# A change to a kernel

A Trainium2 kernel in raw Bass. Each change is traced through the code before it is run; then its result is given, and at the end why.

## The inputs

From the reference program:

~~~python
kernel_name = 'mk_decoder_preln_d1_seqx_r8_8033e1'
~~~

The reference program's inputs, by name, type and shape:

~~~text
x: float32 [8, 256, 128]
ctx_1024: float32 [8, 1601, 128]
fside_BxS2_0: float32 [8, 1601]
L0_attn_WQ_w: float32 [128, 128]
L0_attn_WQ_b: float32 [128]
L0_attn_WK_w: float32 [128, 128]
L0_attn_WK_b: float32 [128]
L0_attn_WV_w: float32 [128, 128]
L0_attn_WV_b: float32 [128]
L0_attn_Wo_w: float32 [128, 128]
L0_attn_Wo_b: float32 [128]
L0_xattn_wq: float32 [128, 128]
L0_xattn_bq: float32 [128]
L0_xattn_wk: float32 [128, 128]
L0_xattn_bk: float32 [128]
L0_xattn_wv: float32 [128, 128]
L0_xattn_bv: float32 [128]
L0_xattn_wo: float32 [128, 128]
L0_xattn_bo: float32 [128]
L0_ffn_gate_w: float32 [8, 128]
L0_ffn_w_gate: float32 [8, 128, 256]
L0_ffn_w_up: float32 [8, 128, 256]
L0_ffn_w_down: float32 [8, 256, 128]
~~~

## The kernel

This version passes the check below. Parts that the changes do not touch are left out, as marked.

~~~python
from contextlib import ExitStack
import numpy as np
import concourse.bass as bass
from concourse import mybir
F32 = mybir.dt.float32
BF16 = mybir.dt.bfloat16
F32R = mybir.dt.float32r
ALU = mybir.AluOpType
ACT = mybir.ActivationFunctionType
AX = mybir.AxisListType
B, T, D, H = 8, 256, 128, 16
DK = D // H
S2 = 1601
E, F = 8, 256
N = B * T
P = 128
NT = N // P
TT = T // P
EPS = 1e-5
SCALE = DK ** -0.5
MASKED = -1e30
G = 4
GJ = 2 * G
KT = -(-S2 // P)
# ... lines 25 to 33 left out
Q_PART = [1, 1, 2, 2, 3, 1]
NPROD = len(K_PART)
PROWS = NPROD * DK
MP = 3
KROWS = MP + PROWS
HALF = P // 2
LOG_SHIFT = 20
CK = 512
NC = N // CK
CT = CK // P
def sems(nc, ctx, names):
    return [ctx.enter_context(nc.semaphore(n)) for n in names.split()]
class Context:
    STORES = NPROD + 1
    LOG_STEPS = 6
    def __init__(self, nc, ctx):
        def sb(name, shape, dt=F32):
            return ctx.enter_context(nc.sbuf_tensor("c_" + name, shape, dt))
        self.wk, self.wv, self.bk, self.bv = sb("wk", [D, D]), sb("wv", [D, D]), sb("bk", [D, 1]), sb("bv", [P, D])
        self.cx = [sb(f"ctx{i}", [D, S2]) for i in range(2)]
        self.keys, self.rest = sb("keys", [D, S2]), sb("rest", [D, S2])
# ... lines 55 to 63 left out
        self.ctx_in, self.stored = [in0, in1], [st0, st1]
    def load(self, sp, io, b, i):
        src = io["ctxT"][:, b * S2:(b + 1) * S2] if isinstance(b, int) else \
            io["ctxT"][:, bass.ds(b * S2, S2)]
        sp.dma_start(self.cx[i][:], src).then_inc(self.ctx_in[i], 16)
    def load_first(self, sp, io):
        for dst, src in ((self.wk, io["xwk"]), (self.bk, io["xbk"]), (self.wv, io["xwv"]),
                         (self.bv, io["xbv"])):
# ... lines 72 to 77 left out
        ready = {1: self.first, 2: self.second, 3: self.third}
# ... lines 79 to 85 left out
    def store_log(self, sp, scr):
        sp.wait_ge(self.log_steps, self.LOG_STEPS)
        for j in range(MP):
            sp.dma_start(scr["lw"][:, j, :, :],
                         self.lp[j][:].unsqueeze(1).broadcast_to([B, 2, S2]))\
              .then_inc(self.stored_log, 16)
# ... lines 92 to 163 left out
    def __init__(self, nc, ctx, tag, kb, qb):
        self.kb, self.qb = kb, qb
        self.stored = sems(nc, ctx, f"{tag}_stored0 {tag}_stored1")
        self.filled = ctx.enter_context(nc.semaphore(f"{tag}_filled"))
        self.loaded = sems(nc, ctx, " ".join(f"{tag}_load_in{i}" for i in range(len(kb))))
        self.fills = 2 * len(kb)
# ... lines 170 to 173 left out
def store_parts(sp, operands, early, late, stored, ready=((None, 0),) * 3):
    o = slice(early, N) if late else slice(0, early)
    for which, (sem, value) in enumerate(ready):
        if sem is not None:
            sp.wait_ge(sem, value)
        for dst, part, parts in operands:
# ... lines 180 to 183 left out
    toks = slice(b * T, (b + 1) * T) if isinstance(b, int) else bass.ds(b * T, T)
    sp.dma_start(stacks.kb[s][0:2 * PROWS, :, :],
                 scr["ks_self"][:, :, :, toks].rearrange("e r n t -> (e r) n t")).then_inc(stacks.loaded[s], 16)
    for par in range(2):
# ... lines 188 to 190 left out
def load_cross_keys(sp, scr, stacks, b, g):
    one = slice(b, b + 1) if isinstance(b, int) else bass.ds(b, 1)
    for par in range(2):
        sp.dma_start(stacks.kb[g][HALF * par:HALF * par + PROWS, :, :],
                     scr["ks"][one, DK * par:DK * (par + 1), :, 2 * g:2 * g + 2, :]
# ... lines 196 to 201 stand in the diff
        self.mv = ctx.enter_context(nc.sbuf_tensor(tag + "meanvar", [P, NT, 2], F32))
        self.rs = ctx.enter_context(nc.sbuf_tensor(tag + "rstd", [P, NT, 2], F32))
        self.eps = ctx.enter_context(nc.sbuf_tensor(tag + "eps", [P, 1], F32))
        self.counted, self.stats, self.rooted, self.ready, self.turned, self.out = sems(
            nc, ctx, " ".join(tag + n for n in "counted_s stats_s rooted_s ready_s turned_s out_s".split()))
def norm_stats(dve, nm, x, b):
    for n in range(TT):
        t = slice(TT * b + n, TT * b + n + 1) if isinstance(b, int) else bass.ds(b * TT + n, 1)
        dve.bn_stats(nm.st[:, t, :].rearrange("p t s -> p (t s)"),
                     x[:, t, :].rearrange("p t d -> p (t d)")).then_inc(nm.counted, 1)
def norm_aggregate(dve, nm, tiles):
    if tiles[0] == 0:
        dve.memset(nm.eps[:], EPS).then_inc(nm.stats, 1)
    dve.wait_ge(nm.counted, tiles[-1] + 1)
    for t in tiles:
        dve.bn_aggr(nm.mv[:, t, :], nm.st[:, t, :]).then_inc(nm.stats, 1)
EARLY_TILES, LAST_TILES = range(NT - TT), range(NT - TT, NT)
def norm_vector(dve, nm, x, xn, roots):
    dve.wait_ge(nm.rooted, roots)
    dve.reciprocal(nm.rs[:, :, 1], nm.rs[:, :, 0]).then_inc(nm.rooted, 1)
    dve.wait_ge(nm.rooted, roots + 1)
    for t in range(NT):
        dve.tensor_scalar(xn[:, t, :], x[:, t, :], nm.mv[:, t, 0:1], nm.rs[:, t, 1:2],
                          ALU.subtract, ALU.mult).then_inc(nm.ready, 1)
def norm_scalar_root(act, nm, tiles):
    act.wait_ge(nm.stats, 1 + tiles[-1] + 1)
    o = slice(tiles[0], tiles[-1] + 1)
    act.activation(nm.rs[:, o, 0], nm.mv[:, o, 1], ACT.Sqrt, bias=nm.eps[:]).then_inc(nm.rooted, 1)
def norm_scalar_out(act, nm, bank2, xnT, c):
    act.wait_ge(nm.turned, c + 1)
    act.copy(xnT[:, c * CK:(c + 1) * CK], bank2[c % 2]).then_inc(nm.out, 1)
def norm_tensor(pe, nm, xn, ident, bank2, c):
    pe.wait_ge(nm.ready, CT * (c + 1))
    if c >= 2:
        pe.wait_ge(nm.out, c - 1)
# ... lines 237 to 242 stand in the diff
        def sb(name, shape, dt=F32):
            return ctx.enter_context(nc.sbuf_tensor("p_" + name, shape, dt))
        names = ["q", "q_swap", "k", "k_swap"]
        w = {n: sb("w" + n, [D, D]) for n in names}
        bias = {n: sb("b" + n, [D, 1]) for n in names}
        wv, bv = sb("wv", [D, D]), sb("bv", [P, D])
        rot = {n: sb("rot" + n, [D, T]) for n in names}
        turned = [[sb(f"t{n}{i}", [D, CK]) for i in range(2)] for n in "qk"]
        part = [operands[0][1], operands[1][1]]
        rest = [sb(f"rest{n}", [D, CK]) for n in "qk"]
        mask32 = sb("mask32", [P, 2, P])
        nm = Norm(nc, ctx, "p_n_")
# ... lines 255 to 260 left out
        with nc.Block() as block:
# ... lines 262 to 338 left out
            def _(dve):
# ... lines 340 to 355 left out
                for c in range(NC):
# ... lines 357 to 373 left out
                    dve.tensor_tensor(
# ... lines 375 to 377 left out
                        .broadcast_to([P, CT, H, DK]), ALU.add).then_inc(drained, 1)
                    for i in range(2):
                        dve.wait_ge(first, 2 * c + i + 1)
                        if c:
# ... lines 382 to 392 stand in the diff
    pe.wait_ge(drained, use - 2)
    for n, t in enumerate(tiles):
        mm = pe.transpose(bank[:, n * P:(n + 1) * P], y[:, t, :], ident[:])
    mm.then_inc(filled, 1)
def tensor_output(pe, filled, drained, use, turned, tiles, bank, yT, wo):
    pe.wait_ge(drained, turned + 1)
    pe.wait_ge(drained, use - 2)
# ... lines 400 to 413 stand in the diff
                    bank[:, 0:len(tiles) * P].rearrange("p (t q) -> p t q", q=P)).then_inc(drained, 1)
def vector_output(dve, filled, drained, use, tiles, bank, x, b):
    n = len(tiles)
    part = x[:, TT * b + tiles[0]:TT * b + tiles[0] + n, :] if isinstance(b, int) else \
# ... lines 418 to 427 left out
def self_ring(u, first, last):
# ... lines 429 to 439 left out
    if u >= 5:
        jobs += [("context values", c) for c in ([0], [1, 2], [3])[u - 5]]
    if not last and u == 5:
        jobs.append(("maxima", 0))
# ... lines 444 to 455 stand in the diff
        kb, qb = stacks.kb, stacks.qb
# ... lines 457 to 459 left out
        nmax, nrest, zero = (sb(n, [P, 2, 2 * GJ]) for n in ("nmax", "nrest", "zero"))
        mparts = sb("mparts", [P, 2, MP, 2 * GJ], BF16)
        mrows = sb("mrows", [4 * MP * GJ, P], BF16)
        ub = [sb(f"u{i}", [P, T]) for i in range(2)]
        rec = [sb(f"rec{i}", [P, TT, 4]) for i in range(2)]
# ... lines 465 to 471 left out
        load_in = stacks.loaded
        values_in = sems(nc, ctx, "s_values_in0 s_values_in1")
        S = S4.rearrange("p (u c w) -> p u c w", u=2, c=2)
        MC = 2 * GJ * MP
        NL = 3
# ... lines 477 to 482 stand in the diff
                def load_values(b, s):
                    vsrc = v_all[:, TT * b:TT * (b + 1)] if isinstance(b, int) else \
                        v_all[:, bass.ds(b * TT, TT)]
                    sp.dma_start(vv[s][:].rearrange("p t h v -> p (t h v)"),
                                 vsrc.rearrange("p t h v -> p (t h v)")).then_inc(values_in[s], 16)
# ... lines 488 to 493 left out
                load_values(0, 0)
                store_parts(sp, operands, N // 2, 1, stacks.stored)
# ... lines 496 to 501 stand in the diff
                    if not first and not last:
                        sp.wait_ge(scored, SU * b)
                        load_self_operands(sp, scr, stacks, b + 1, 1 - s)
                        sp.wait_ge(valued, SU * b)
                        load_values(b + 1, 1 - s)
# ... lines 507 to 523 stand in the diff
                    par, qt, gj, cnt = self_banks()[a]
# ... lines 525 to 562 left out
                def batch(b, s, half, first, last):
                    n0, rb = b * SU, (SA + 1 + CH if first else SA + 1 + SRING - 3)
                    use, k = base(b, first), 0
                    for u in range(SU):
# ... lines 567 to 586 left out
                        for kind, a in self_ring(u, first, last):
# ... lines 588 to 594 left out
                            elif kind == "context keys":
                                context.tensor_keys(pe, filled, drained, use + k, ring[r], s, half, a)
# ... lines 597 to 606 stand in the diff
                            else:
                                tensor_output(pe, filled, drained, use + k, turned, a, ring[r],
                                              yT, wo)
                            k += 1
                        if u == 1:
                            pe.wait_ge(values_in[s], (half + 1) * 16)
                        if u > 0:
                            values(n0 + u - 1, u - 1, s, None if first and u == 1 else b * G + (u - 1) // 2)
# ... lines 615 to 625 stand in the diff
                    act.wait_ge(valued, gn * 2 + 2)
                    if wait:
                        act.wait_ge(normed, gn - 1)
                    act.copy(ub[group % 2][:], U[:, 0:T]).then_inc(evac, 1)
                def batch(b, s, half, first, last):
                    for u in range(SU):
# ... lines 632 to 643 left out
                        if u == 4:
# ... lines 645 to 651 stand in the diff
                    pool.wait_ge(drained, use)
                    pool.tensor_tensor(mparts[:, :, 0, :], nmax[:], zero[:], ALU.add).then_inc(msplit, 1)
# ... lines 654 to 661 left out
                pool.memset(zero[:], 0.0).then_inc(set_up, 1)
                pool.tensor_tensor(x[:], x[:], bo[:].unsqueeze(1).broadcast_to([P, NT, D]), ALU.add)\
                    .then_inc(biased, 1)
                pool.wait_ge(set_up, 1)
                split(0, SA)
# ... lines 667 to 684 stand in the diff
                    par, qt, gj, cnt = self_banks()[a]
# ... lines 686 to 703 left out
                def batch(b, s, half, first, last):
                    use, rb, k = base(b, first), (SA + 1 + CH if first else SA + 1 + SRING - 3), 0
                    for u in range(SU):
                        for kind, a in self_ring(u, first, last):
# ... lines 708 to 712 left out
                            elif kind == "context keys":
                                context.vector_keys(dve, filled, drained, use + k, ring[r], a, b, first)
# ... lines 715 to 814 stand in the diff
def cross_banks():
# ... lines 816 to 832 left out
    if kt in (5, 7) and g == 0 and not first:
# ... lines 834 to 837 left out
def cross_uses(first, last):
    return sum(len(cross_ring(g, kt, first, last)) for g in range(G) for kt in range(KT))
def over_batches(eng, batch):
    batch(0, True, False)
# ... lines 842 to 848 stand in the diff
            return ctx.enter_context(nc.sbuf_tensor("x_" + name, shape, dt))
        kb, qb = stacks.kb, stacks.qb
        vv = [sb(f"v{i}", [P, KT, 4, VW]) for i in range(G)]
# ... lines 852 to 854 left out
        nmax, nrest, zero = (sb(n, [P, 2, 2 * TT]) for n in ("nmax", "nrest", "zero"))
        mparts = sb("mparts", [P, 2, MP, 2 * TT], BF16)
        mrows = sb("mrows", [4 * MP * TT, P], BF16)
        ub = [sb(f"u{i}", [P, T]) for i in range(2)]
        rec = [sb(f"rec{i}", [P, TT, 4]) for i in range(2)]
        y = sb("y", [P, TT, D])
        yT = sb("yT", [D, TT, P])
        (w_in, set_up, filled, drained, maxed, scored, exped, valued, evac, normed, msplit) = sems(
# ... lines 863 to 872 stand in the diff
        assert UM % 3 == 0
# ... lines 874 to 877 left out
        AFTER = PRO + U0 + (B - 2) * UM + UL
# ... lines 879 to 919 stand in the diff
                                    maxima_rows(n, (g + 1) % G)
                                n = n + 1
                over_batches(sp, batch)
            @block.tensor
            def _(pe):
                def scores_rows(use, r, g, a, wait):
# ... lines 926 to 939 left out
                    mm.then_inc(filled, 1)
                def turn_maxima(use, r, groups):
                    pe.wait_ge(msplit, groups * 4)
                    pe.wait_ge(drained, use - 2)
# ... lines 944 to 951 stand in the diff
                    for par in range(2):
                        for j in range(2):
                            t = 2 * j + par
                            mm = pe.matmul(U[32 * t:32 * t + VW, 0:T], vv[g][0:m, kt, t, :],
# ... lines 956 to 979 left out
                def batch(b, first, last):
                    use, k = base(b, first), 0
                    for g in range(G):
                        for kt in range(KT):
# ... lines 984 to 988 left out
                            for kind, a in jobs:
# ... lines 990 to 992 left out
                                if a == 0:
                                    pe.wait_ge(load_in[(g + ahead) % G],
# ... lines 995 to 997 left out
                            if tail and u + 1 < UNITS:
# ... lines 999 to 1007 stand in the diff
                                    continue
                                elif kind == "maxima":
# ... lines 1010 to 1018 left out
                                else:
                                    tensor_output(pe, filled, drained, use + k, turned, a, ring[r],
                                                  yT, wo)
# ... lines 1022 to 1028 stand in the diff
                tensor_turn(pe, filled, drained, n, AFTER, range(TT), ring[n % 3], y, ident)
                tensor_output(pe, filled, drained, n + 1, n, range(TT), ring[(n + 1) % 3], yT, wo)
            @block.scalar
            def _(act):
# ... lines 1033 to 1138 left out
class Experts:
    def __init__(self, nc, ctx):
        def sb(name, shape):
            return ctx.enter_context(nc.sbuf_tensor("e_" + name, shape, F32))
        self.wr, self.rank = sb("wr", [D, E]), sb("rank", [P, E])
        self.wg, self.wu, self.wd = sb("wg", [D, E, F]), sb("wu", [D, E, F]), sb("wd", [P, E, FT, D])
        self.w_in, = sems(nc, ctx, "e_w_in")
    def load(self, sp, io):
        for dst, src in ((self.wr, io["wr"]), (self.rank, io["rank"]), (self.wg, io["wg"]),
                         (self.wu, io["wu"]), (self.wd, io["wd"])):
            sp.dma_start(dst[:], src).then_inc(self.w_in, 16)
    def self_stacks(self):
        keys = self.wd[:].rearrange("p e f d -> p (e f d)").bitcast(BF16)
        queries = [w[:].rearrange("p e f -> p (e f)").bitcast(BF16) for w in (self.wg, self.wu)]
        return ([keys[:, i * GJ * T:(i + 1) * GJ * T].rearrange("p (n t) -> p n t", n=GJ) for i in range(2)],
                [q[:, 0:2 * GJ * T].rearrange("p (c n t) -> p c n t", c=2, n=GJ) for q in queries])
def expert_stage(nc, io, banks, x, xn, xnT, ident, out, nm, experts):
    with ExitStack() as ctx:
        def sb(name, shape, dt=F32):
            return ctx.enter_context(nc.sbuf_tensor("e_" + name, shape, dt))
        wr, rank, wg, wu, wd, w_in = (experts.wr, experts.rank, experts.wg, experts.wu, experts.wd,
                                      experts.w_in)
# ... lines 1161 to 1181 left out
            def _(sp):
                def store(c):
                    sp.wait_ge(added, (c + 1) * E * CT)
                    dst = out[c * CK:(c + 1) * CK, :] if isinstance(c, int) else out[bass.ds(c * CK, CK), :]
                    sp.dma_start(dst.rearrange("(t p) d -> p t d", p=P), tiles(res, c))\
                      .then_inc(stored_out, 16)
                with sp.Fori(0, NC) as c:
                    store(c)
                sp.wait_ge(stored_out, 16 * NC)
# ... lines 1191 to 1228 left out
                def piece(c, first):
                    for e in range(E):
                        for f in range(FT):
                            hidden_units(c, FT * e + f, first)
                        if e > 0:
                            down(c, e - 1, first)
                        elif not first:
                            down(c - 1, E - 1, False)
# ... lines 1237 to 1360 left out
def decoder_layer(nc, io, out):
    with ExitStack() as ctx:
        def sb(name, shape, dt=F32):
            return ctx.enter_context(nc.sbuf_tensor(name, shape, dt))
        def scratch(name, shape, dt):
            return nc.dram_tensor(name, shape, dt, kind="Internal").ap()
        scr = {
# ... lines 1368 to 1372 left out
            "qs_self": scratch("scr_qs_self", [2 * DK, NPROD, GJ, N], BF16),
        }
        x, xn, xnT = sb("x", [P, NT, D]), sb("xn", [P, NT, D]), sb("xnT", [D, N])
# ... lines 1376 to 1382 stand in the diff
        ring = [ctx.enter_context(nc.psum_tensor(f"ring{i}", [P, 512], F32)) for i in range(3)]
# ... lines 1384 to 1390 stand in the diff
                [held.enter_context(nc.sbuf_tensor(f"x_q{i}", [P, 2, T], BF16)) for i in range(G)])
            lent = [k[:].rearrange("p j k -> p (j k)")[:, 0:N] for k in cross_stacks.kb] + \
# ... lines 1393 to 1408 stand in the diff
    perm = np.array([(4 * g + 2 * j + par) * DK + d
                     for par in range(2) for d in range(DK) for g in range(G) for j in range(2)])
    swap = np.array([(e // DK) * DK + (e % DK + DK // 2) % DK for e in perm])
# ... lines 1412 to 1447 left out
    arrays, io = {}, {}
# ... lines 1449 to 1451 left out
        io[name] = nc.dram_tensor(f"in_{name}", a.shape, mybir.dt.from_np(a.dtype),
                                  kind="ExternalInput").ap()
# ... lines 1454 to 1457 left out
~~~

## The check

Each version is built for the chip and then run in the instruction-level simulator with its race detector on. The run must end, and the outputs must be finite and agree with the reference within bounds. A version can fail by a data race, a semaphore race, a deadlock, NaN or inf, wrong values, a read of memory that it has not written, or a refusal by the build. The simulator fills memory that was never written with NaN and refuses most reads of bytes that still belong to an earlier tile.

## Change 1, to the kernel above

~~~diff
--- before.py
+++ after.py
@@ -196,6 +196,12 @@
                      .rearrange("o d r j k -> (o d r) j k")).then_inc(stacks.loaded[g], 16)
         sp.dma_start(stacks.kb[g][HALF * par + PROWS:HALF * par + KROWS, :, :],
                      scr["lw"][one].rearrange("o m j k -> (o m) j k")).then_inc(stacks.loaded[g], 16)
+def load_cross_queries(sp, scr, stacks, b, g):
+    toks = slice(b * T, (b + 1) * T) if isinstance(b, int) else bass.ds(b * T, T)
+    for par in range(2):
+        sp.dma_start(stacks.qb[g][HALF * par:HALF * par + PROWS, :, :],
+                     scr["qs"][DK * par:DK * (par + 1), :, 2 * g:2 * g + 2, toks]
+                     .rearrange("d r n t -> (d r) n t")).then_inc(stacks.loaded[g], 16)
 class Norm:
     def __init__(self, nc, ctx, tag):
         self.st = ctx.enter_context(nc.sbuf_tensor(tag + "stats", [P, NT, 6], F32))
@@ -237,6 +243,88 @@
     for t in range(CT):
         mm = pe.transpose(bank2[c % 2][:, t * P:(t + 1) * P], xn[:, CT * c + t, :], ident[:])
     mm.then_inc(nm.turned, 1)
+class Queries:
+    def __init__(self, nc, ctx, xn, xnT):
+        def sb(name, shape, dt=F32):
+            return ctx.enter_context(nc.sbuf_tensor("q_" + name, shape, dt))
+        self.w, self.b, self.sb, self.bo = sb("w", [D, D]), sb("b", [D, 1]), sb("sb", [D, 1]), sb("bo", [P, D])
+        self.st, self.mv, self.rs = sb("stats", [P, TT, 6]), sb("meanvar", [P, TT, 2]), sb("rstd", [P, TT])
+        self.xn = xn[:, 0:TT, :]
+        self.part = [xn[:, TT + j, :].bitcast(BF16) for j in range(3)]
+        self.xnT, self.whole, self.rest, self.zero = (xnT[:, j * T:(j + 1) * T] for j in range(4))
+        self.var, self.eps, self.power = (sb(n, [P, TT]) for n in ("var", "eps", "power"))
+        (self.w_in, self.scaled, self.counted, self.stats, self.shifted, self.seen, self.seen_out,
+         self.seen_stats, self.rooted, self.ready, self.cleared, self.split, self.biased) = sems(
+            nc, ctx, "q_w_in q_scaled q_counted q_stats q_shifted q_seen q_seen_out q_seen_stats q_rooted "
+                     "q_ready q_cleared q_split q_biased")
+    def tile(self, x, c, n):
+        t = slice(TT * c + n, TT * c + n + 1) if isinstance(c, int) else bass.ds(c * TT + n, 1)
+        return x[:, t, :].rearrange("p t d -> p (t d)")
+    def load(self, sp, io):
+        for dst, src in ((self.w, io["xwq"]), (self.b, io["xbq"]), (self.bo, io["xbo"])):
+            sp.dma_start(dst[:], src).then_inc(self.w_in, 16)
+    def store(self, sp, scr, stored, c):
+        toks = slice(c * T, (c + 1) * T) if isinstance(c, int) else bass.ds(c * T, T)
+        sp.wait_ge(self.split, c * 4 + 4)
+        for r in range(NPROD):
+            sp.dma_start(scr["qs"][:, r, :, toks], self.part[Q_PART[r] - 1]).then_inc(stored, 16)
+    def vector_scale(self, dve):
+        dve.wait_ge(self.w_in, 48)
+        dve.tensor_scalar(self.sb[:], self.b[:], SCALE, None, ALU.mult).then_inc(self.scaled, 1)
+        dve.wait_ge(self.scaled, 1)
+    def vector_stats(self, dve, x, c):
+        dve.sem_inc(self.seen_out, 1)
+        for n in range(TT):
+            dve.bn_stats(self.st[:, n, :], self.tile(x, c, n)).then_inc(self.counted, 1)
+        dve.wait_ge(self.counted, c * TT + TT)
+        dve.sem_inc(self.seen_stats, 1)
+        for n in range(TT):
+            dve.bn_aggr(self.mv[:, n, :], self.st[:, n, :]).then_inc(self.stats, 1)
+    def vector_norm(self, dve, x, c):
+        dve.wait_ge(self.rooted, c + 1)
+        for n in range(TT):
+            dve.tensor_scalar(self.xn[:, n, :], self.tile(x, c, n), self.mv[:, n, 0:1], self.rs[:, n:n + 1],
+                              ALU.subtract, ALU.mult).then_inc(self.ready, 1)
+    def vector_turned(self, dve, bank):
+        return dve.tensor_copy(self.xnT, bank[:, T:2 * T])
+    def vector_whole(self, dve, bank, c):
+        if not isinstance(c, int) or c > 0:
+            dve.wait_ge(self.split, c * 4)
+        return dve.tensor_scalar(self.whole, bank[:, T:2 * T], SCALE, self.sb[:], ALU.mult, ALU.add)
+    def tensor_turn(self, pe, bank, c, ident):
+        pe.wait_ge(self.ready, c * TT + TT)
+        for n in range(TT):
+            mm = pe.transpose(bank[:, T + n * P:T + (n + 1) * P], self.xn[:, n, :], ident[:])
+        return mm
+    def tensor_project(self, pe, drained, turned, bank):
+        pe.wait_ge(drained, turned + 1)
+        return pe.matmul(bank[:, T:2 * T], self.w[:], self.xnT, start=True, stop=True)
+    def pool_clear(self, pool):
+        for tile, value in ((self.zero, 0.0), (self.eps[:], EPS), (self.power[:], -0.5)):
+            pool.memset(tile, value).then_inc(self.cleared, 1)
+        pool.wait_ge(self.cleared, 3)
+    def pool_root(self, pool, c):
+        pool.wait_ge(self.stats, c * TT + TT)
+        pool.tensor_tensor(self.var[:], self.mv[:, :, 1], self.eps[:], ALU.add).then_inc(self.shifted, 1)
+        pool.wait_ge(self.shifted, c + 1)
+        pool.tensor_tensor(self.rs[:], self.var[:], self.power[:], ALU.pow).then_inc(self.rooted, 1)
+    def pool_split(self, pool, drained, use, stored, c):
+        if not isinstance(c, int) or c > 0:
+            pool.wait_ge(stored, c * (16 * NPROD))
+        pool.wait_ge(drained, use + 1)
+        pool.tensor_tensor(self.part[0], self.whole, self.zero, ALU.add).then_inc(self.split, 1)
+        pool.wait_ge(self.split, c * 4 + 1)
+        pool.tensor_tensor(self.rest, self.whole, self.part[0], ALU.subtract).then_inc(self.split, 1)
+        pool.wait_ge(self.split, c * 4 + 2)
+        pool.tensor_tensor(self.part[1], self.rest, self.zero, ALU.add).then_inc(self.split, 1)
+        pool.wait_ge(self.split, c * 4 + 3)
+        pool.tensor_tensor(self.part[2], self.rest, self.part[1], ALU.subtract).then_inc(self.split, 1)
+    def pool_bias(self, pool, x, c):
+        tiles = x[:, TT * c:TT * (c + 1), :] if isinstance(c, int) else x[:, bass.ds(c * TT, TT), :]
+        pool.wait_ge(self.ready, c * TT + TT)
+        pool.sem_inc(self.seen, 1)
+        pool.tensor_tensor(tiles, tiles, self.bo[:].unsqueeze(1).broadcast_to([P, TT, D]), ALU.add)\
+            .then_inc(self.biased, 1)
 def self_projection_stage(nc, io, scr, banks, x, xn, xnT, v_all, bo, U, stacks, operands, mask,
                           ident, identb, context):
     with ExitStack() as ctx:
@@ -382,11 +470,13 @@
                             dve.wait_ge(third, 2 * (c - 1) + i + 1)
                         dve.tensor_tensor(rest[i][:], turned[i][0][:], part[i][0][:, o], ALU.subtract)\
                            .then_inc(rest_s, 1)
-def tensor_sums(pe, filled, evac, drained, use, bank, u, groups, ident):
+def tensor_sums(pe, filled, evac, drained, use, bank, u, groups, ident, beside=None):
     pe.wait_ge(evac, groups)
     pe.wait_ge(drained, use - 2)
     for t in range(TT):
         mm = pe.transpose(bank[:, t * P:(t + 1) * P], u[:, t * P:(t + 1) * P], ident[:])
+    if beside is not None:
+        mm = beside(bank)
     mm.then_inc(filled, 1)
 def tensor_turn(pe, filled, drained, use, last_sums, tiles, bank, y, ident):
     pe.wait_ge(drained, last_sums + 1)
@@ -400,14 +490,16 @@
     for n, t in enumerate(tiles):
         mm = pe.matmul(bank[:, n * D:(n + 1) * D], yT[:, t, :], wo[:], start=True, stop=True)
     mm.then_inc(filled, 1)
-def vector_sums(dve, filled, normed, drained, use, group, g, bank, rec, y):
+def vector_sums(dve, filled, normed, drained, use, group, g, bank, rec, y, beside=None):
     sums = bank[:, 0:TT * P].rearrange("p (q h c) -> p q h c", q=TT, h=4)
     dve.wait_ge(filled, use + 1)
     dve.reciprocal(rec[:], sums[:, :, :, DK]).then_inc(normed, 1)
     dve.wait_ge(normed, group + 1)
-    dve.tensor_tensor(y[:, :, 4 * DK * g:4 * DK * (g + 1)].rearrange("p q (h d) -> p q h d", h=4),
-                      sums[:, :, :, 0:DK], rec[:].unsqueeze(3).broadcast_to([P, TT, 4, DK]),
-                      ALU.mult).then_inc(drained, 1)
+    ins = dve.tensor_tensor(y[:, :, 4 * DK * g:4 * DK * (g + 1)].rearrange("p q (h d) -> p q h d", h=4),
+                            sums[:, :, :, 0:DK], rec[:].unsqueeze(3).broadcast_to([P, TT, 4, DK]), ALU.mult)
+    if beside is not None:
+        ins = beside(bank)
+    ins.then_inc(drained, 1)
 def vector_turn(dve, filled, drained, use, tiles, bank, yT):
     dve.wait_ge(filled, use + 1)
     dve.tensor_copy(yT[:, tiles[0]:tiles[-1] + 1, :],
@@ -444,12 +536,16 @@
     return jobs
 def over_pairs(eng, batch):
     batch(0, 0, 0, True, False)
-    with eng.Fori(0, B // 2 - 1) as i:
-        batch(i * 2 + 1, 1, i, False, False)
+    batch(1, 1, 0, False, False)
+    with eng.Fori(0, B // 2 - 2) as i:
         batch(i * 2 + 2, 0, i + 1, False, False)
+        batch(i * 2 + 3, 1, i + 1, False, False)
+    batch(B - 2, 0, B // 2 - 1, False, False)
     batch(B - 1, 1, B // 2 - 1, False, True)
+def third_on(b):
+    return not isinstance(b, int) or b >= 2
 def self_attention_stage(nc, io, scr, ring, S4, U, x, v_all, bo, stacks, operands, mask, next_stacks,
-                         ident, identb, context, next_norm):
+                         ident, identb, context, queries):
     with ExitStack() as ctx:
         def sb(name, shape, dt=F32):
             return ctx.enter_context(nc.sbuf_tensor("s_" + name, shape, dt))
@@ -477,6 +573,8 @@
         def base(b, first):
             return SA + 1 + CH if first else (b - 1) * SRING + SA + 1 + SRING - 3
         AFTER = base(B - 1, False) + SRING - SA - 1
+        TURNED = 6
+        q_stored = next_stacks.stored[0]
         with nc.Block() as block:
             @block.sync
             def _(sp):
@@ -496,6 +594,7 @@
                 load_self_operands(sp, scr, stacks, 1, 1)
                 load_values(1, 1)
                 sp.dma_start(wo[:], io["swo"]).then_inc(wo_in, 16)
+                queries.load(sp, io)
                 maxima_rows(SA, 0)
                 sp.wait_ge(stacks.stored[1], 16 * 2 * NPROD)
                 def batch(b, s, half, first, last):
@@ -507,17 +606,28 @@
                         context.load(sp, io, b + 1, 1 - s)
                     if not first:
                         context.store(sp, scr, b - 1, 1 - s, drained, base(b, False))
+                    if isinstance(b, int) and b == 1:
+                        context.store_log(sp, scr)
                     if last:
-                        context.store_log(sp, scr)
                         sp.wait_ge(next_stacks.filled, next_stacks.fills)
+                        sp.wait_ge(context.stored[0], 2 * 16 * context.STORES)
+                        sp.wait_ge(context.stored_log, 16 * MP)
+                        sp.wait_ge(q_stored, 16 * NPROD * (B - 3))
+                        for g in range(G):
+                            load_cross_keys(sp, scr, next_stacks, 0, g)
+                            load_cross_queries(sp, scr, next_stacks, 0, g)
                     n = base(b, first)
                     for u in range(SU):
                         for kind, a in self_ring(u, first, last):
                             if kind == "maxima":
                                 maxima_rows(n, 1 - s)
                             n = n + 1
+                    if third_on(b):
+                        queries.store(sp, scr, q_stored, b - 2)
                 over_pairs(sp, batch)
                 context.store(sp, scr, B - 1, 1, drained, AFTER)
+                for c in (B - 2, B - 1):
+                    queries.store(sp, scr, q_stored, c)
             @block.tensor
             def _(pe):
                 def scores_rows(use, r, s, a, wait):
@@ -597,10 +707,17 @@
                             elif kind == "context values":
                                 context.tensor_values(pe, filled, drained, use + k, ring[r], s, a)
                             elif kind == "sums":
+                                beside = None
                                 if u == 1:
                                     last_sums = use + k
+                                    if third_on(b):
+                                        def beside(bank, use=use + k):
+                                            return queries.tensor_project(pe, drained, use - TURNED, bank)
+                                elif u == 7 and not first:
+                                    def beside(bank):
+                                        return queries.tensor_turn(pe, bank, b - 1, ident)
                                 tensor_sums(pe, filled, evac, drained, use + k, ring[r], ub[a % 2],
-                                            b * G + a + 1 - (G if u == 1 else 0), ident)
+                                            b * G + a + 1 - (G if u == 1 else 0), ident, beside)
                             elif kind == "turn":
                                 turned = use + k
                                 tensor_turn(pe, filled, drained, use + k, last_sums, a, ring[r], y, ident)
@@ -615,11 +732,15 @@
                 pe.wait_ge(wo_in, 16)
                 over_pairs(pe, batch)
                 values(B * SU - 1, SU - 1, 1, None)
-                tensor_sums(pe, filled, evac, drained, AFTER, ring[AFTER % 3],
-                            ub[(G - 1) % 2], B * G, ident)
+                tensor_sums(pe, filled, evac, drained, AFTER, ring[AFTER % 3], ub[(G - 1) % 2], B * G, ident,
+                            lambda bank: queries.tensor_project(pe, drained, AFTER - 2, bank))
                 n = AFTER + 1
                 tensor_turn(pe, filled, drained, n, AFTER, range(TT), ring[n % 3], y, ident)
                 tensor_output(pe, filled, drained, n + 1, n, range(TT), ring[(n + 1) % 3], yT, wo)
+                pe.wait_ge(drained, n)
+                queries.tensor_turn(pe, ring[(n + 2) % 3], B - 1, ident).then_inc(filled, 1)
+                pe.wait_ge(drained, n + 1)
+                queries.tensor_project(pe, drained, n + 2, ring[(n + 3) % 3]).then_inc(filled, 1)
             @block.scalar
             def _(act):
                 def evacuate(group, gn, wait):
@@ -645,7 +766,6 @@
                             context.scalar_second(act, s, b)
                 over_pairs(act, batch)
                 evacuate(G - 1, B * G - 1, True)
-                norm_scalar_root(act, next_norm, EARLY_TILES)
             @block.gpsimd
             def _(pool):
                 def split(b, use):
@@ -667,18 +787,31 @@
                 for half in range(2):
                     pool.wait_ge(stacks.stored[half], 16 * 2 * NPROD)
                 next_stacks.fill(pool, range(G - 1), 1.0)
+                queries.pool_clear(pool)
                 def batch(b, s, half, first, last):
                     context.pool_rest(pool, s, b, first)
                     n = base(b, first)
                     for u in range(SU):
                         for kind, a in self_ring(u, first, last):
+                            if kind == "sums" and u == 1:
+                                projected = n
                             n = n + 1
                             if kind == "scores" and a == SA - 1:
                                 split(b + 1, n)
                     if first:
                         next_stacks.fill(pool, [G - 1], 1.0)
+                    else:
+                        queries.pool_root(pool, b - 1)
+                    if third_on(b):
+                        queries.pool_split(pool, drained, projected, q_stored, b - 2)
                     context.pool_third(pool, s, b)
+                    if not first:
+                        queries.pool_bias(pool, x, b - 1)
                 over_pairs(pool, batch)
+                queries.pool_split(pool, drained, AFTER, q_stored, B - 2)
+                queries.pool_root(pool, B - 1)
+                queries.pool_split(pool, drained, AFTER + 4, q_stored, B - 1)
+                queries.pool_bias(pool, x, B - 1)
             @block.vector
             def _(dve):
                 def row_max(use, r, a):
@@ -715,100 +848,42 @@
                             elif kind == "context values":
                                 context.vector_values(dve, filled, drained, use + k, ring[r], s, half, a)
                             elif kind == "sums":
+                                beside = None
+                                if u == 1 and third_on(b):
+                                    def beside(bank):
+                                        return queries.vector_whole(dve, bank, b - 2)
+                                elif u == 7 and not first:
+                                    def beside(bank):
+                                        return queries.vector_turned(dve, bank)
                                 vector_sums(dve, filled, normed, drained, use + k,
-                                            b * G + a - (G if u == 1 else 0), a, ring[r], rec[a % 2], y)
+                                            b * G + a - (G if u == 1 else 0), a, ring[r], rec[a % 2], y,
+                                            beside)
                             elif kind == "turn":
                                 vector_turn(dve, filled, drained, use + k, a, ring[r], yT)
                             else:
                                 vector_output(dve, filled, drained, use + k, a, ring[r], x, b - 1)
                                 done = use + k + 1
                             k += 1
+                        if u == 5 and not first:
+                            dve.wait_ge(drained, done)
+                            queries.vector_stats(dve, x, b - 1)
                         if u == 6 and not first:
-                            dve.wait_ge(drained, done)
-                            norm_stats(dve, next_norm, x, b - 1)
-                            if last:
-                                norm_aggregate(dve, next_norm, EARLY_TILES)
+                            queries.vector_norm(dve, x, b - 1)
                 dve.wait_ge(biased, 1)
+                queries.vector_scale(dve)
                 over_pairs(dve, batch)
                 vector_sums(dve, filled, normed, drained, AFTER, B * G - 1, G - 1, ring[AFTER % 3],
-                            rec[(G - 1) % 2], y)
+                            rec[(G - 1) % 2], y, lambda bank: queries.vector_whole(dve, bank, B - 2))
                 n = AFTER + 1
                 vector_turn(dve, filled, drained, n, range(TT), ring[n % 3], yT)
                 vector_output(dve, filled, drained, n + 1, range(TT), ring[(n + 1) % 3], x, B - 1)
                 dve.wait_ge(drained, n + 2)
-                norm_stats(dve, next_norm, x, B - 1)
-def query_stage(nc, io, scr, banks, x, xn, xnT, stacks, operands, ident, nm, context):
-    with ExitStack() as ctx:
-        def sb(name, shape, dt=F32):
-            return ctx.enter_context(nc.sbuf_tensor("q_" + name, shape, dt))
-        w, bias, sbias, bo = sb("w", [D, D]), sb("b", [D, 1]), sb("sb", [D, 1]), sb("bo", [P, D])
-        whole = sb("whole", [D, N])
-        part = operands[0][1]
-        rest = [sb(f"rest{i}", [D, CK]) for i in range(NC)]
-        def piece(c):
-            return slice(c * CK, (c + 1) * CK)
-        (w_in, scaled, proj, first, whole_s, rest_s, second, third, biased) = sems(
-            nc, ctx, "q_w_in q_scaled q_proj q_first q_whole q_rest q_second q_third q_biased")
-        with nc.Block() as block:
-            @block.sync
-            def _(sp):
-                for dst, src in ((w, io["xwq"]), (bias, io["xbq"]), (bo, io["xbo"])):
-                    sp.dma_start(dst[:], src).then_inc(w_in, 16)
-                sp.wait_ge(context.stored[0], 2 * 16 * context.STORES)
-                sp.wait_ge(context.stored_log, 16 * MP)
-                for g in range(G):
-                    load_cross_keys(sp, scr, stacks, 0, g)
-                store_parts(sp, operands, CK, 0, stacks.stored, [(n, 1) for n in (first, second, third)])
-            @block.tensor
-            def _(pe):
-                norm_tensor(pe, nm, xn, ident, banks[5:7], 0)
-                for c in range(NC):
-                    if c + 1 < NC:
-                        norm_tensor(pe, nm, xn, ident, banks[5:7], c + 1)
-                    if c == 0:
-                        pe.wait_ge(w_in, 48)
-                    pe.wait_ge(nm.out, c + 1)
-                    pe.matmul(banks[c], w[:], xnT[:, c * CK:(c + 1) * CK],
-                              start=True, stop=True).then_inc(proj, 1)
-            @block.scalar
-            def _(act):
-                norm_scalar_root(act, nm, LAST_TILES)
-                norm_scalar_out(act, nm, banks[5:7], xnT, 0)
-                for c in range(NC + 1):
-                    if c + 1 < NC:
-                        norm_scalar_out(act, nm, banks[5:7], xnT, c + 1)
-                    if c < NC:
-                        act.wait_ge(whole_s, c + 1)
-                        act.copy(part[0][:, piece(c)], whole[:, piece(c)]).then_inc(first, 1)
-                    if c > 0:
-                        act.wait_ge(rest_s, c)
-                        act.copy(part[1][:, piece(c - 1)], rest[c - 1][:]).then_inc(second, 1)
-            @block.gpsimd
-            def _(pool):
-                pool.wait_ge(nm.ready, NT)
-                pool.wait_ge(w_in, 48)
-                pool.tensor_tensor(x[:], x[:], bo[:].unsqueeze(1).broadcast_to([P, NT, D]), ALU.add)\
-                    .then_inc(biased, 1)
-            @block.vector
-            def _(dve):
-                norm_aggregate(dve, nm, LAST_TILES)
-                norm_vector(dve, nm, x, xn, 2)
-                dve.wait_ge(w_in, 48)
-                dve.tensor_scalar(sbias[:], bias[:], SCALE, None, ALU.mult).then_inc(scaled, 1)
-                dve.wait_ge(scaled, 1)
-                for c in range(NC + 2):
-                    if c < NC:
-                        dve.wait_ge(proj, c + 1)
-                        dve.tensor_scalar(whole[:, piece(c)], banks[c], SCALE, sbias[:], ALU.mult, ALU.add)\
-                           .then_inc(whole_s, 1)
-                    if 0 < c <= NC:
-                        dve.wait_ge(first, c)
-                        dve.tensor_tensor(rest[c - 1][:], whole[:, piece(c - 1)],
-                                          part[0][:, piece(c - 1)], ALU.subtract).then_inc(rest_s, 1)
-                    if c > 1:
-                        dve.wait_ge(second, c - 1)
-                        dve.tensor_tensor(part[2][:, piece(c - 2)], rest[c - 2][:],
-                                          part[1][:, piece(c - 2)], ALU.subtract).then_inc(third, 1)
+                queries.vector_stats(dve, x, B - 1)
+                queries.vector_norm(dve, x, B - 1)
+                dve.wait_ge(filled, n + 3)
+                queries.vector_turned(dve, ring[(n + 2) % 3]).then_inc(drained, 1)
+                dve.wait_ge(filled, n + 4)
+                queries.vector_whole(dve, ring[(n + 3) % 3], B - 1).then_inc(drained, 1)
 XA = 2 * 2 * TT * RC + 2
 NG = B * G
 EARLY = 8
@@ -842,7 +917,7 @@
     with eng.Fori(1, B - 1) as b:
         batch(b, False, False)
     batch(B - 1, False, True)
-def cross_attention_stage(nc, io, scr, ring, S4, U, x, stacks, operands, ident, identb, context, next_norm,
+def cross_attention_stage(nc, io, scr, ring, S4, U, x, stacks, ident, identb, context, next_norm,
                           experts):
     with ExitStack() as ctx:
         def sb(name, shape, dt=F32):
@@ -863,10 +938,11 @@
             nc, ctx, "x_w_in x_set_up x_ring_filled x_ring_drained x_maxed x_scored x_exped x_valued "
                      "x_evac x_normed x_msplit")
         m_in = sems(nc, ctx, "x_max_in0 x_max_in1 x_max_in2 x_max_in3")
+        values_in = sems(nc, ctx, "x_values_in0 x_values_in1 x_values_in2 x_values_in3")
         load_in = stacks.loaded
         S = S4.rearrange("p (u c w) -> p u c w", u=2, c=2)
         MC = 2 * TT * MP
-        NL = 7
+        NL = 6
         UNITS = G * KT
         PRO = XA + 1 + EARLY
         U0, UM, UL = cross_uses(True, False), cross_uses(False, False), cross_uses(False, True)
@@ -879,41 +955,33 @@
         with nc.Block() as block:
             @block.sync
             def _(sp):
-                for i in range(2):
-                    sp.wait_ge(context.stored[i], 16 * context.STORES * (B // 2 + 1))
-                sp.wait_ge(context.stored_log, 16 * MP)
-                def load(b, g):
+                def load_values(b, g):
                     one = slice(b, b + 1) if isinstance(b, int) else bass.ds(b, 1)
-                    toks = slice(b * T, (b + 1) * T) if isinstance(b, int) else bass.ds(b * T, T)
-                    for par in range(2):
-                        sp.dma_start(qb[g][HALF * par:HALF * par + PROWS, :, :],
-                                     scr["qs"][DK * par:DK * (par + 1), :, 2 * g:2 * g + 2, toks]
-                                     .rearrange("d r n t -> (d r) n t"))\
-                          .then_inc(load_in[g], 16)
                     sp.dma_start(vv[g][:].rearrange("p t h v -> p (t h v)"),
                                  scr["v"][one, :, g * KT * 4 * VW:(g + 1) * KT * 4 * VW]
-                                 .rearrange("o p v -> (o p) v")).then_inc(load_in[g], 16)
+                                 .rearrange("o p v -> (o p) v")).then_inc(values_in[g], 16)
                 def maxima_rows(use, g):
                     sp.wait_ge(drained, use + 1)
                     for par in range(2):
                         row = HALF * par + KROWS
                         sp.dma_start(qb[g][row:row + MP, :, :].rearrange("p j q -> p (j q)"),
                                      mrows[MC * par:MC * (par + 1), :]).then_inc(m_in[g], 16)
-                sp.wait_ge(stacks.stored[0], 16 * NPROD)
                 for g in range(G):
-                    load(0, g)
-                store_parts(sp, operands, CK, 1, stacks.stored)
+                    load_values(0, g)
                 sp.dma_start(wo[:], io["xwo"]).then_inc(w_in, 16)
                 maxima_rows(XA, 0)
                 experts.load(sp, io)
-                sp.wait_ge(stacks.stored[1], 16 * NPROD)
+                for i in range(2):
+                    sp.wait_ge(context.stored[i], 16 * context.STORES * (B // 2 + 1))
+                sp.wait_ge(stacks.stored[0], 16 * NPROD * B)
                 def batch(b, first, last):
                     n = base(b, first)
                     for g in range(G):
                         if not (first and g == 0) and not (last and g > 0):
                             sp.wait_ge(valued, b * UNITS + g * KT)
                             load_cross_keys(sp, scr, stacks, b if g == 0 else b + 1, (g - 1) % G)
-                            load(b if g == 0 else b + 1, (g - 1) % G)
+                            load_cross_queries(sp, scr, stacks, b if g == 0 else b + 1, (g - 1) % G)
+                            load_values(b if g == 0 else b + 1, (g - 1) % G)
                         for kt in range(KT):
                             for kind, a in cross_ring(g, kt, first, last):
                                 if kind == "maxima":
@@ -944,8 +1012,10 @@
                     pe.transpose(ring[r][:].bitcast(BF16)[0:2 * MC, 0:P],
                                  mparts[:].rearrange("p c m n -> p (c m n)"), identb[:])\
                       .then_inc(filled, 1)
-                def values(n, g, kt, groups):
+                def values(n, g, kt, groups, b):
                     pe.wait_ge(exped, n + 1)
+                    if kt == 0:
+                        pe.wait_ge(values_in[g], (b + 1) * 16)
                     if kt == 0 and groups is not None:
                         pe.wait_ge(evac, groups)
                     m = P if kt < KT - 1 else LAST
@@ -999,9 +1069,9 @@
                                 scores_columns(b, u + 1, first)
                             if u > 0:
                                 pg, pk = divmod(u - 1, KT)
-                                values(b * UNITS + u - 1, pg, pk, None if first and pg == 0 else b * G + pg)
+                                values(b * UNITS + u - 1, pg, pk, None if first and pg == 0 else b * G + pg, b)
                             elif not first:
-                                values(b * UNITS - 1, G - 1, KT - 1, None)
+                                values(b * UNITS - 1, G - 1, KT - 1, None, b - 1)
                             for kind, a in jobs:
                                 r = (start_bank(first) + k) % 3
                                 if kind == "scores":
@@ -1022,7 +1092,7 @@
                                 k += 1
                 pe.wait_ge(w_in, 16)
                 over_batches(pe, batch)
-                values(B * UNITS - 1, G - 1, KT - 1, None)
+                values(B * UNITS - 1, G - 1, KT - 1, None, B - 1)
                 tensor_sums(pe, filled, evac, drained, AFTER, ring[AFTER % 3],
                             ub[(G - 1) % 2], NG, ident)
                 n = AFTER + 1
@@ -1376,7 +1446,7 @@
         mask = sb("mask", [P, 2, 4, P], BF16)
         ident, identb = sb("ident", [P, P]), sb("identb", [P, P], BF16)
         v_all, bo = sb("v_all", [P, NT, H, VW]), sb("self_bo", [P, D])
-        query_norm, expert_norm = Norm(nc, ctx, "q_n_"), Norm(nc, ctx, "e_n_")
+        expert_norm = Norm(nc, ctx, "e_n_")
         experts = Experts(nc, ctx)
         self_stacks = Stacks(nc, ctx, "s", *experts.self_stacks())
         S4 = ctx.enter_context(nc.psum_tensor("S4", [P, 4 * 512], F32))
@@ -1384,7 +1454,7 @@
         U = ctx.enter_context(nc.psum_tensor("U", [P, 512], F32))
         banks = [S4[:, 512 * i:512 * (i + 1)] for i in range(4)] + [r[:] for r in ring] + [U[:]]
         with ExitStack() as held:
-            context = Context(nc, held)
+            context, queries = Context(nc, held), Queries(nc, held, xn, xnT)
             cross_stacks = Stacks(
                 nc, held, "x",
                 [held.enter_context(nc.sbuf_tensor(f"x_k{i}", [P, 2, S2], BF16)) for i in range(G)],
@@ -1393,16 +1463,12 @@
                    [k[:].bitcast(BF16)[:, 0:N] for k in (context.keys, context.rest)]
             self_operands = [(scr["qs_self"], [lent[0], lent[1], lent[4]], Q_PART),
                              (scr["ks_self"], [lent[2], lent[3], lent[5]], K_PART)]
-            v_lent = v_all[:].rearrange("p t h v -> p (t h v)").bitcast(BF16)
-            query_operands = [(scr["qs"], [v_lent[:, 0:N], v_lent[:, N:2 * N], lent[4]], Q_PART)]
             self_projection_stage(nc, io, scr, banks, x, xn, xnT, v_all, bo, U[:], self_stacks,
                                   self_operands, mask, ident, identb, context)
             self_attention_stage(nc, io, scr, ring, S4[:], U, x, v_all, bo, self_stacks, self_operands,
-                                 mask, cross_stacks, ident, identb, context, query_norm)
-            query_stage(nc, io, scr, banks, x, xn, xnT, cross_stacks, query_operands, ident, query_norm,
-                        context)
-            cross_attention_stage(nc, io, scr, ring, S4[:], U, x, cross_stacks, query_operands, ident,
-                                  identb, context, expert_norm, experts)
+                                 mask, cross_stacks, ident, identb, context, queries)
+            cross_attention_stage(nc, io, scr, ring, S4[:], U, x, cross_stacks, ident, identb, context,
+                                  expert_norm, experts)
         expert_stage(nc, io, banks, x, xn, xnT, ident, out, expert_norm, experts)
 def _layouts(a):
     c = np.ascontiguousarray
~~~

### Trace

1. Hunks in order.
- `load_cross_queries`: two DMAs per group into `qb[g]`, each adding 16 to `loaded[g]`.
- `Queries`: small SBUF tiles, views of `xn` and `xnT`, 13 semaphores.
- `tensor_sums`/`vector_sums`: optional `beside` on columns T:2T of the same ring bank.
- `over_pairs`: batch 1 and batch 6 peeled; `third_on`.
- Self stage, sync: `queries.load`, earlier `store_log`, first cross loads in the last batch, per-batch query stores.
- Self stage, PE/DVE/Pool: turn, project, stats, norm, root, split and bias per batch; ACT root dropped.
- `query_stage` removed.
- Cross stage: values get `values_in[g]`, `NL` 7 to 6, waits moved.
- Top level: `query_norm` and `query_operands` removed.

2. Batches. `batch(0)`, `batch(1,1,0)`, a loop of `B // 2 - 2` = 2 trips giving b = 2,3 and 4,5 with half 1 and 2, then 6 and 7 with half 3. Every batch runs once, with the old parity. `third_on` is false for 0 and 1, true for loop values, 6 and 7. Query projections therefore cover c = 0..5 in batches 2..7, and c = 6, 7 in the tails.

3. Views. `xn[:, TT + j, :]` is 128 fp32, bitcast to 256 bf16 = T; tiles 2, 3, 4 hold parts, 0 and 1 hold the normalised input. `xnT` gives four disjoint 256-column pieces: turned, whole, rest, zero. The self and cross stages do not otherwise receive `xn` or `xnT`. The projection stage used them in an earlier `nc.Block()`. `zero`, `eps` and `power` are written by `pool_clear` and waited with `cleared` 3 before the Pool reads them.

4. Ring bank sharing. Sums occupy `bank[:, 0:256]`, the extra work 256:512, so both fit 512 fp32. The fp32 transpose or the `start=True` matmul clears bits over the bank, but nothing there accumulates, and data is not cleared. `filled` rises only on the last PE instruction; TensorE matmuls complete in order per the Trainium skill's TensorE page. On DVE, `ins = dve.tensor_tensor(y...)` has no increment when `beside` exists; only the later instruction raises `drained`. Can PE read `y` too soon? The TensorE page calls the DVE queue strict FIFO, and the VectorE page says a next op normally waits for the pipe to empty. The later operation reads PSUM and writes SBUF like its predecessor, so its completion should follow. Small residual doubt over how the detector counts it.

5. Turned to project. At batch b, u = 7, PE transposes c = b-1 and DVE copies to `xnT`. At the next u = 1, `tensor_project` waits `drained` >= use-6+1 = use-5, while `tensor_sums` already waits use-2. Any turn at least three uses back is covered. The exact ring lines are left out. In the last batch u = 7 still has context values [3] printed in `self_ring`; if that follows the sums, the sums use is AFTER-2, which matches `AFTER - 2`. The explicit wait is then drained >= AFTER-1, as needed.

6. Tail counts, n = AFTER+1. Turn makes drained n+1, output n+2, `vector_turned` n+3, `vector_whole` n+4 = AFTER+5. PE waits n before bank (n+2)%3, whose previous use is n-1: correct. It waits n+1 before (n+3)%3, previous use n: correct. Project waits (n+2)+1 = n+3: correct. DVE waits filled n+3 and n+4: correct. Pool's `AFTER + 4` waits AFTER+5: correct.

7. Norm chain. Batch 1, c = 0: counted 2, stats 2, shifted 1, rooted 1, ready 2. Batch 4, c = 3: 8, 8, 4, 4, 8. Tail, c = 7: 16, 16, 8, 8, 16. Is `rs` overwritten while DVE still reads it? Pool's own `pool_bias` for c-1 waited `ready` c*TT before the next root. Is `mv` overwritten while Pool reads it? DVE waited `rooted` for c-1 first. `xn` and `xnT` reuse is held by DVE's `filled` wait on the PE read. The bias writes x only after both norm reads raised `ready`.

8. Deadlock question at u = 6. DVE waits for a Pool root, which follows `split(b + 1, n)`. That split serves `("maxima", 0)` at u = 5, so its scores precede it. Previous batch's bias needs only that batch's u = 6. PE at u = 7 waits ready 2b, produced at DVE u = 6. No cycle. `done` must be set by u = 5; its job lines are left out, so that cannot be checked.

9. Query split and stores. Split c waits c*96 on `stored`, six DMAs of 16 per c; store c cannot be issued before split c, so no later DMA fills the count. `vector_whole` waits c*4 before replacing `whole`. c = 0 gives zero; c = 7 gives 672 and 28. In the last batch sync waits 96*5: exactly stores c = 0..4 were issued then. The first cross query load reads c = 0, complete. The DMA pairs [16, 8, 256] with a 128-by-256 source: equal element counts. The corresponding old store lines are left out and the Trainium skill does not state a builder shape rule.

10. First reads of weights. DVE waits `w_in` 48 before all batches. PE's project follows `drained`, Pool's bias follows `ready`, both after that wait; `w` and `bo` are covered. Sync issues these loads before `maxima_rows(SA, 0)`.

11. Early cross loads. Sync waits `filled`, so the ones-fill precedes loads into `kb` and `qb`; Pool's fill waited both self stores of the lent memory. Context batch 0 is guarded by the same `2 * 16 * context.STORES` the removed stage used, with every `context.store` of index 0 already issued. `store_log` now runs in batch 1 and waits six log steps; their producers are left out, so a cycle there is not excluded by printed lines.

12. Cross counts. Keys make four DMAs per group, queries two: 6 = `NL`. Values: one DMA per group per batch, PE waits (b+1)*16 at kt 0, and reload waits `valued` for the consumed group. `load_values(0, g)` precedes the full context waits, but batch 0's store was awaited in the self stage. Later batches follow the five-set waits and `16 * NPROD * B`, which also retires the reads of `xn`.

13. Operands. Pool operands are all SBUF; DVE has one PSUM input in each new instruction. `ALU.pow` on Pool: the Trainium skill does not say it is illegal, or legal. Growth in space is about 1.3 KiB less the removed Norm's 0.6 KiB; the total cannot be formed.

14. Weighing. No printed line gives a certain failure. The riskiest new access is PE's read of `xnT` and the `y` write whose completion rests on the following DVE instruction; `pe.wait_ge(drained, turned + 1)` closes the former, DVE queue order the latter. Open points are the log steps, the position of `done`, `pow`, the DMA shapes and space. The forecast is a pass.

Verdict before the run: it passes the check (chance of passing: 72 in 100).

### Result

The version passed the check.

## Why change 1 passed

A near version failed with a data race:

~~~text
RaceCondition: Single-core race (core 0)
WRITE(x_v3) without proper synchronization with prior op READ(q_part0) that updates x_stored0 to 768, but this WRITE only waited on x_stored0 >= 672. Both are SDMA packets (numbered per (queue, engine) ring, over the whole run, in the order their producers registered them): prior is packets on HWDGE queue of SP (qSPDynamicHW) engines 0,1,2,3,4,5,6,7,8,9,10,11,12,13,14,15 (#238 on engine 0); current is packets on HWDGE queue of SP (qSPDynamicHW) engines 0,1,2,3,4,5,6,7,8,9,10,11,12,13,14,15 (#242 on engine 0): the two DMAs spray these bytes over their engines differently (or the simulator does  [cut]
[cut]
~~~

From that version to this one (the hunks that bear on the fault; 5 others are left out):

~~~diff
--- before.py
+++ after.py
@@ -245,17 +245,17 @@
     mm.then_inc(nm.turned, 1)
 class Queries:
-    def __init__(self, nc, ctx):
+    def __init__(self, nc, ctx, xn, xnT):
         def sb(name, shape, dt=F32):
             return ctx.enter_context(nc.sbuf_tensor("q_" + name, shape, dt))
         self.w, self.b, self.sb, self.bo = sb("w", [D, D]), sb("b", [D, 1]), sb("sb", [D, 1]), sb("bo", [P, D])
         self.st, self.mv, self.rs = sb("stats", [P, TT, 6]), sb("meanvar", [P, TT, 2]), sb("rstd", [P, TT])
-        self.xn, self.xnT = sb("xn", [P, TT, D]), sb("xnT", [D, T])
-        self.whole, self.rest, self.zero = sb("whole", [D, T]), sb("rest", [D, T]), sb("zero", [D, T])
-        self.part = [sb(f"part{j}", [D, T], BF16) for j in range(3)]
+        self.xn = xn[:, 0:TT, :]
+        self.part = [xn[:, TT + j, :].bitcast(BF16) for j in range(3)]
+        self.xnT, self.whole, self.rest, self.zero = (xnT[:, j * T:(j + 1) * T] for j in range(4))
         self.var, self.eps, self.power = (sb(n, [P, TT]) for n in ("var", "eps", "power"))
-        (self.w_in, self.scaled, self.counted, self.stats, self.shifted, self.seen, self.rooted, self.ready,
-         self.cleared, self.split, self.biased) = sems(
-            nc, ctx, "q_w_in q_scaled q_counted q_stats q_shifted q_seen q_rooted q_ready q_cleared q_split "
-                     "q_biased")
+        (self.w_in, self.scaled, self.counted, self.stats, self.shifted, self.seen, self.seen_out,
+         self.seen_stats, self.rooted, self.ready, self.cleared, self.split, self.biased) = sems(
+            nc, ctx, "q_w_in q_scaled q_counted q_stats q_shifted q_seen q_seen_out q_seen_stats q_rooted "
+                     "q_ready q_cleared q_split q_biased")
     def tile(self, x, c, n):
         t = slice(TT * c + n, TT * c + n + 1) if isinstance(c, int) else bass.ds(c * TT + n, 1)
@@ -1453,5 +1455,5 @@
         banks = [S4[:, 512 * i:512 * (i + 1)] for i in range(4)] + [r[:] for r in ring] + [U[:]]
         with ExitStack() as held:
-            context = Context(nc, held)
+            context, queries = Context(nc, held), Queries(nc, held, xn, xnT)
             cross_stacks = Stacks(
                 nc, held, "x",
@@ -1464,8 +1466,6 @@
             self_projection_stage(nc, io, scr, banks, x, xn, xnT, v_all, bo, U[:], self_stacks,
                                   self_operands, mask, ident, identb, context)
-            with ExitStack() as between:
-                queries = Queries(nc, between)
-                self_attention_stage(nc, io, scr, ring, S4[:], U, x, v_all, bo, self_stacks, self_operands,
-                                     mask, cross_stacks, ident, identb, context, queries)
+            self_attention_stage(nc, io, scr, ring, S4[:], U, x, v_all, bo, self_stacks, self_operands,
+                                 mask, cross_stacks, ident, identb, context, queries)
             cross_attention_stage(nc, io, scr, ring, S4[:], U, x, cross_stacks, ident, identb, context,
                                   expert_norm, experts)
~~~

The easiest place to break was the end of the last query's stores. `queries.store(sp, scr, q_stored, c)` for c = 7 takes the semaphore from 672 to 768. The self stage waits no further than 672, in `pool.wait_ge(stored, c * (16 * NPROD))`. The cross stage issues `load_values(0, g)` before `sp.wait_ge(stacks.stored[0], 16 * NPROD * B)`.

In the near version `part` was allocated by `sb(f"part{j}", ...)` inside `with ExitStack() as between:`, which closes before the cross stage. `x_v3` evidently received those bytes. The message names exactly this: a write of `x_v3` against the read of `q_part0` that brings `x_stored0` to 768, with only 672 waited. The last of the six stores does read part 0, since `Q_PART` ends in 1.

Here `self.part = [xn[:, TT + j, :].bitcast(BF16) for j in range(3)]` puts the parts in `xn`, and the small tiles are held by `Queries(nc, held, xn, xnT)`. Cross-stage tiles therefore cannot take these bytes. `xn` is not passed to the cross stage, whose sync queue waits for 768 before `xn` goes to the expert stage.

The rule, from the message and the Trainium skill's DMA page, is that a DMA's full semaphore count shows its reads finished. A shared SP queue is no substitute where the two DMAs spray these bytes over their engines differently.

The trace in hindsight. Steps 3 and 12 decided it: the parts are views of `xn`, unused by the cross stage, and the 768 wait "also retires the reads of `xn`". The trace did not ask what the early value loads could overwrite, and step 14 ranked `xnT` and `y` as the riskiest accesses instead. One detail of step 13 is false, without effect on the forecast: not each new DVE instruction has a PSUM input. Only those of `vector_turned` and `vector_whole` read PSUM; `bn_stats`, `bn_aggr` and the `tensor_scalar` calls in `vector_norm` and `vector_scale` read SBUF alone. The pass settles, for the checker, the DMA shapes in step 9, `ALU.pow` and space in step 13, the log steps in step 11, and `done` in step 8. Steps 5, 8 and 11 rested partly on left-out lines. Step 4's completion of the `y` write was an inference, accepted by the detector; on a chip it is not run.

To carry over. When a store's source tile is freed or moved at a stage boundary, compare the last full semaphore count with the highest count waited before the next stage's first DMA into bytes that may be reused.
